# A change to a kernel

A Trainium2 kernel in raw Bass. Each change is traced through the code before it is run; then its result is given, and at the end why.

## The inputs

From the reference program:

~~~python
kernel_name = 'mk_prb_d1_jaxref_r8_b3a478'
_drawn_inputs = setup_inputs
def setup_inputs(seed: int=0):
    np.random.seed(seed)
    _w = jnp.asarray
    def _L0_attn_setup():
        import jax, jax.numpy as jnp
        import numpy as np
        B, N, D_MODEL, H, D_HEAD = (1, 256, 128, 16, 64)
        A0, A1, LIM = (1.0, 1.0, 1.0)
        def _fastmax_causal_p1(q, k, v):
            qn = jnp.max(jnp.linalg.norm(q, axis=-1), axis=-1)[..., None, None]
            kn = jnp.max(jnp.linalg.norm(k, axis=-1), axis=-1)[..., None, None]
            q = LIM * q / qn
            k = LIM * k / kn
            n = q.shape[2]
            kv = jnp.cumsum(k[..., :, None] * v[..., None, :], axis=2)
            num = A0 * jnp.cumsum(v, axis=2) + A1 * jnp.einsum('bhnd,bhnde->bhne', q, kv)
            ksum = jnp.cumsum(k, axis=2)
            den = A0 * jnp.arange(1, n + 1, dtype=q.dtype) + A1 * jnp.einsum('bhnd,bhnd->bhn', q, ksum)
            return num / den[..., None]
        key = jax.random.key(seed)
        ks = jax.random.split(key, 6)
        s = 1.0 / np.sqrt(D_MODEL).astype(np.float32)
        return {'X': jax.random.normal(ks[0], (B, N, D_MODEL), jnp.float32), 'Wq': jax.random.normal(ks[1], (H * D_HEAD, D_MODEL), jnp.float32) * s, 'Wk': jax.random.normal(ks[2], (H * D_HEAD, D_MODEL), jnp.float32) * s, 'Wv': jax.random.normal(ks[3], (H * D_HEAD, D_MODEL), jnp.float32) * s, 'Wo': jax.random.normal(ks[4], (D_MODEL, H * D_HEAD), jnp.float32) * s, 'bo': jnp.zeros((D_MODEL,), jnp.float32)}
    _L0_attn_in = _L0_attn_setup()
    def _L0_ffn_setup():
        import jax, jax.numpy as jnp
        import numpy as np
        NUM_EXPERTS = 8
        TOP_K = 2
        B, T, D, F = (4, 256, 128, 352)
        key = jax.random.key(seed)
        ks = jax.random.split(key, 5)
        return {'x': jax.random.normal(ks[0], (B, T, D), dtype=jnp.float32), 'router_w': jax.random.normal(ks[1], (D, NUM_EXPERTS), dtype=jnp.float32) * 0.02, 'gate_proj': jax.random.normal(ks[2], (NUM_EXPERTS, D, F), dtype=jnp.float32) * 0.02, 'up_proj': jax.random.normal(ks[3], (NUM_EXPERTS, D, F), dtype=jnp.float32) * 0.02, 'down_proj': jax.random.normal(ks[4], (NUM_EXPERTS, F, D), dtype=jnp.float32) * 0.02}
    _L0_ffn_in = _L0_ffn_setup()
    _d = {'L0_attn_X': _L0_attn_in['X'], 'L0_attn_Wq': _L0_attn_in['Wq'], 'L0_attn_Wk': _L0_attn_in['Wk'], 'L0_attn_Wv': _L0_attn_in['Wv'], 'L0_attn_Wo': _L0_attn_in['Wo'], 'L0_attn_bo': _L0_attn_in['bo'], 'L0_ffn_router_w': _L0_ffn_in['router_w'], 'L0_ffn_gate_proj': _L0_ffn_in['gate_proj'], 'L0_ffn_up_proj': _L0_ffn_in['up_proj'], 'L0_ffn_down_proj': _L0_ffn_in['down_proj']}
    _x0 = _d['L0_attn_X']
    _d['L0_attn_X'] = jax.random.normal(jax.random.fold_in(jax.random.key(seed), 1), (8, 1024, 128), dtype=_x0.dtype)
    del _x0
    return _d
def setup_inputs(seed=0):
    import zlib
    import numpy as np
    out = dict(_drawn_inputs(seed))
    spreads = {'L0_attn_bo': (0.0, 0.42)}
    factors = {'L0_ffn_router_w': 8.0,
     'L0_ffn_gate_proj': 8.0,
     'L0_ffn_up_proj': 8.0,
     'L0_ffn_down_proj': 8.0,
     'L0_attn_Wq': 8.0,
     'L0_attn_Wk': 8.0}
    for name, (base, spread) in spreads.items():
        noise = np.random.default_rng([zlib.crc32(name.encode()), seed]).standard_normal(out[name].shape)
        drawn = base * np.exp(spread * noise) if base else spread * noise
        out[name] = jnp.asarray(drawn.astype(out[name].dtype))
    for name, factor in factors.items():
        out[name] = (out[name] * factor).astype(out[name].dtype)
    return out
~~~

## The kernel

This version passes the check below. Parts that the changes do not touch are left out, as marked.

~~~python
import numpy as np
import concourse.bass as bass
from concourse import mybir
from contextlib import ExitStack
B, N, D = 8, 1024, 128
H, DH = 16, 64
E, F = 8, 352
P = 128
C = B * N // P
CB = N // P
HP = H // 2
NCP = CB // 2
# ... lines 13 to 26 stand in the diff
XR = 2 * CB
NB = 8
PIECES = [(b, 0, CB) for b in range(B - 1)] + [(B - 1, 0, CB // 2), (B - 1, CB // 2, CB)]
EPS = 1e-5
def build(nc, x, wkq, wv, wo, bo, rw, gate_up_w, down_head, down_tail, out):
    f32, f32r, bf16 = mybir.dt.float32, mybir.dt.float32r, mybir.dt.bfloat16
    i32 = mybir.dt.int32
    ALU, ACT, AX = mybir.AluOpType, mybir.ActivationFunctionType, mybir.AxisListType
    xs_d = nc.dram_tensor("sorted_tokens", (SLOTS, ROW), f32, kind="Internal").ap()
    ys_d = nc.dram_tensor("expert_rows", (K2 * B * N + SPARE * P, D), f32, kind="Internal").ap()
    ctx = ExitStack()
    with ctx:
        at = [nc.sbuf_base]
        def place(name, shape, dt=f32, size=4):
            n = size
            for d in shape[1:]:
                n *= d
            t = nc.alloc_sbuf_tensor_at(name, shape, dt, offset=at[0])
            at[0] += -(-n // 32) * 32
            return t
        at[0] = -(-at[0] // 32) * 32
        xa = place("xa", [P, C, D])
        ident = place("ident", [P, P])
        WoT = place("WoT", [P, HP, D])
        bob = place("bob", [P, D])
        causal = place("causal", [P, DH])
        before, ones = place("before", [P, P], bf16, 2), place("ones", [P, P], bf16, 2)
        nsel, psel = place("nsel", [P, 32]), place("psel", [P, P])
        fmask, floor = place("fmask", [P, 4]), place("floor", [P, 1])
        negf = place("negf", [P, 2])
# ... lines 57 to 63 stand in the diff
        onesf = place("onesf", [P, SUB])
        tile_e, tile_r = place("tile_e", [P, TILES + 3], i32), place("tile_r", [P, TILES + 3], i32)
        bns, mv = place("bns", [P, CB, 6]), place("mv", [P, CB, 2])
        tv, tr, tt = place("tv", [P, CB]), place("tr", [P, CB]), place("tt", [P, CB])
        L, L2, eqw = place("L", [P, 2, CB, E]), place("L2", [P, CB, E]), place("eqw", [P, CB, E])
        oh = place("oh", [P, K2, CB, E])
# ... lines 70 to 81 left out
        cq, R = place("cq", [P, 2]), place("R", [P, 4, 2])
        cvec = place("cvec", [P, HP])
        cntf = place("cntf", [P, 2])
        VC = place("VC", [P, 2, HP, V1], bf16, 2)
        sel = place("sel", [P, SUB, DH], bf16, 2)
        over_w = at[0]
        Wh, Wl = place("Wh", [P, 2 * H * DH], f32r), place("Wl", [P, 2 * H * DH], f32r)
        sq = place("sq", [P, 4, 512])
        over_x = at[0]
        xTh, xTl = place("xTh", [P, NCP, 2, P], f32r), place("xTl", [P, NCP, 2, P], f32r)
        wvraw = place("wvraw", [P, H * DH])
        at[0] += 4 * 3 * NCP * P - 2560
        Wvh, Wvl = place("Wvh", [P, H * DH], f32r), place("Wvl", [P, H * DH], f32r)
        xn = place("xn", [P, XR, ROW])
        shared = at[0]
        ks = place("ks", [P, NCP, HP, 2 * P])
        qs = place("qs", [P, NCP, HP, 2 * P])
        over_v = at[0]
        vaug = place("vaug", [P, 2, 2, HP, V1])
        A_at = at[0]
        A = place("A", [P, 2, 2, HP, DH])
# ... lines 103 to 105 left out
        num_at = at[0]
        num = place("num", [P, HP, 2, DH])
        numT = place("numT", [P, HP, P])
        yv = place("yv", [P, HP, DH])
        rden = place("rden", [P, 2, 2, 4])
        end_att = at[0]
        at[0] = over_w
        gu = place("gu", [P, E, 2, F])
        assert at[0] <= over_x
# ... lines 115 to 134 stand in the diff
        ge = place("ge", [P, TILES + 2, E])
        iot = place("iot", [P, TILES + 2])
        tef = place("tef", [P, TILES + 2])
        rowf = place("rowf", [P, TILES + 2])
        assert at[0] <= shared + 4 * 2 * P * HP * 2
        at[0] = shared + 4 * 2 * P * HP * NCP
# ... lines 141 to 146 stand in the diff
        end4 = at[0]
        assert max(end_att, end4) <= nc.sbuf_usable_end, (end_att, end4, nc.sbuf_usable_end)
        bank = [ctx.enter_context(nc.psum_tensor(f"bank{n}", [P, 512], f32)) for n in range(NB)]
        sems = {}
        def sem(name):
            sems[name] = ctx.enter_context(nc.semaphore(name))
            return sems[name]
        s_pass = sem("s_pass")
        x_in, w_in = [sem(f"x_in{n}") for n in range(B)], [sem(f"w_in{n}") for n in range(5)]
        s_pool, s_const, s_late = sem("s_pool"), sem("s_const"), sem("s_late")
        s_chain, s_bs, s_stat, s_sqrt, s_rs = sem("s_chain"), sem("s_bs"), sem("s_stat"), sem("s_sqrt"), sem("s_rs")
        s_wh, s_wl, s_wrl, s_wvh, s_wvl = sem("s_wh"), sem("s_wl"), sem("s_wrl"), sem("s_wvh"), sem("s_wvl")
        z_tail = sem("z_tail")
        n_xn = sem("n_xn")
        a_x, a_l, a_f, a_n, a_vc, a_c, a_r, a_KT, a_S, a_D, a_I, a_N, a_V, a_T, a_O = (
            sem(f"a_{n}") for n in ("x", "l", "f", "n", "vc", "c", "r", "KT", "S", "D", "I", "N", "V", "T", "O"))
        e_xh, e_xs, e_L, e_f, e_sq, e_mx, e_xsr, e_vcf, e_vc, e_R, e_c, e_rk, e_kn, e_A, e_st, e_rd, e_num, e_v, e_nT, e_y = (
            sem(f"e_{n}") for n in ("xh", "xs", "L", "f", "sq", "mx", "xsr", "vcf", "vc", "R", "c", "rk", "kn", "A", "st",
                                    "rd", "num", "v", "nT", "y"))
        e_n1 = sem("e_n1")
        s_mx, s_croot, s_mm, s_exp, s_rows = sem("s_mx"), sem("s_croot"), sem("s_mm"), sem("s_exp"), sem("s_rows")
        e_q0, e_q, r_slot, r_pad = sem("e_q0"), sem("e_q"), sem("r_slot"), sem("r_pad")
        c_m = [sem("c_m0"), sem("c_m1")]
# ... lines 170 to 180 stand in the diff
        def ev(n, c, k=0):
            return n * (c + AHEAD) + k + 1
# ... lines 183 to 190 stand in the diff
            return 3 if b < B - 1 else 1
        def uses_x(G):
# ... lines 193 to 281 left out
        def pbank(*job):
            return bank[AT[job] % NB]
# ... lines 284 to 309 left out
        def _(sp):
            sp.dma_start(xa[:, 0:CB, :], x[0]).then_inc(x_in[0], 16)
            sp.dma_start(wraw[:, 0:H * DH], wkq[:, 0:H * DH]).then_inc(w_in[0], 16)
            sp.dma_start(wraw[:, H * DH:2 * H * DH], wkq[:, H * DH:2 * H * DH]).then_inc(w_in[1], 16)
            sp.dma_start(rwf[:], rw).then_inc(w_in[2], 16)
            sp.dma_start(xa[:, CB:2 * CB, :], x[1]).then_inc(x_in[1], 16)
            sp.dma_start(wvraw[:], wv).then_inc(w_in[3], 16)
            sp.dma_start(WoT[:], wo).then_inc(w_in[4], 16)
            sp.dma_start(bob[:], bo.rearrange("(a d) -> a d", a=1).broadcast_to([P, D])).then_inc(w_in[4], 16)
            for n in range(2, B):
                sp.dma_start(xa[:, n * CB:(n + 1) * CB, :], x[n]).then_inc(x_in[n], 16)
            sp.wait_ge(s_blank, 2)
            sp.dma_start(xs_d[E * CAP:SLOTS, :].rearrange("(t p) d -> p t d", p=P), blank[:]).then_inc(z_tail, 16)
            sp.wait_ge(a_n, 2 * B * NCP)
            for n in range(E):
# ... lines 325 to 331 stand in the diff
            sp.dma_start(dn[0:F - 2 * P, 2], down_tail).then_inc(f_dn, 16)
            for k in range(K2):
# ... lines 334 to 357 stand in the diff
                for k in range(K2):
                    rows = ys_d[(b + B * k) * N:(b + B * k + 1) * N, :].rearrange("(p c) d -> p c d", p=P)
                    sp.dma_start(er[:, b % OB, k, lo:hi], rows[:, lo:hi, :]).then_inc(o_in[n], 16)
            for s in range(OB):
                sp.wait_ge(o_out[s], 16 * sum(b % OB == s for b, lo, hi in PIECES))
        @block.gpsimd
        def _(pool):
            pool.memset(ident[:], 0.0).then_inc(s_pool, 1)
            pool.wait_ge(s_pool, 1)
            pool.affine_select(out=ident[:], in_=ident[:], compare_op=ALU.not_equal, fill=1.0,
                               base=0, pattern=[[-1, P]], channel_multiplier=1).then_inc(s_const, 1)
            pool.wait_ge(s_wl, 2)
            for t, v in ((blank[:], 0.0), (psel[:], 0.0), (sel[:], 0.0), (tri[:], 1.0), (before[:], 1.0), (ones[:], 1.0),
                         (onesf[:], 1.0), (first[:], 1.0),
                         (xsr[:], 0.0), (pre[:, 0:1], 0.0), (vaug[:, :, :, :, DH:V1], 1.0), (xn[:, :, D:ROW], 0.0)):
                pool.memset(t, v).then_inc(s_pool, 1)
            pool.wait_ge(s_pool, 13)
            pool.iota(blank[:, :, DST], pattern=[[P, TAIL]], base=K2 * B * N + E * P, channel_multiplier=1,
                      allow_small_or_imprecise_dtypes=True).then_inc(s_blank, 2)
            pool.affine_select(out=tri[:], in_=tri[:], compare_op=ALU.is_ge, fill=0.0,
                               base=0, pattern=[[1, P]], channel_multiplier=-1).then_inc(s_late, 1)
            pool.affine_select(out=before[:], in_=before[:], compare_op=ALU.is_gt, fill=0.0,
                               base=0, pattern=[[1, P]], channel_multiplier=-1).then_inc(s_late, 1)
            pool.iota(ord8[:], pattern=[[-1, E]], base=E, channel_multiplier=0,
                      allow_small_or_imprecise_dtypes=True).then_inc(s_late, 1)
            pool.iota(run[:], pattern=[[CAP, E]], base=0, channel_multiplier=0,
                      allow_small_or_imprecise_dtypes=True).then_inc(s_late, 1)
            pool.iota(iop[:], pattern=[[0, 1]], base=0, channel_multiplier=1,
                      allow_small_or_imprecise_dtypes=True).then_inc(s_late, 1)
            pool.iota(cntf[:, 0:1], pattern=[[0, 1]], base=0, channel_multiplier=DH,
                      allow_small_or_imprecise_dtypes=True).then_inc(s_late, 1)
            pool.iota(meta[:].rearrange("p (b c) k m -> p b c k m", b=B)[:, :, :, :, 0],
                      pattern=[[N, B], [1, CB], [B * N, K2]], base=0, channel_multiplier=CB,
                      allow_small_or_imprecise_dtypes=True).then_inc(s_late, 1)
            pool.memset(first[:, :, 0:1], 0.0).then_inc(s_late, 1)
            pool.iota(dump[:], pattern=[[P, RT]], base=K2 * B * N, channel_multiplier=1).then_inc(s_late, 1)
            pool.wait_ge(s_late, 9)
            for g in range(4):
                pool.affine_select(out=psel[:], in_=psel[:], compare_op=ALU.not_equal, fill=1.0, base=-32 * g,
                                   pattern=[[-1, 2], [0, DH]], channel_multiplier=1).then_inc(s_late, 1)
                pool.wait_ge(s_late, 10 + g)
            for n in range(6):
                pool.affine_select(out=sel[:], in_=sel[:], compare_op=ALU.not_equal, fill=1.0,
                                   base=-(DH * (n // 3) + SUB * (n % 3)), pattern=[[-1, SUB], [0, DH]],
                                   channel_multiplier=1).then_inc(s_late, 1)
# ... lines 403 to 415 left out
            def within(step, n):
                if n == 0:
                    pool.wait_ge(a_N, 2 * step + 1)
                if n == 1:
                    pool.wait_ge(a_V, min(2 * (step + 2) + 2, 2 * C))
                if n == 2:
                    pool.wait_ge(a_O, step)
                if n == 3:
                    pool.wait_ge(a_D, 2 * (step + 1) + 2)
                if n == 4:
                    pool.wait_ge(a_T, step + 1)
            for b in range(B):
                pool.wait_ge(r_slot, b + 1)
                if b == 0:
                    pool.wait_ge(z_tail, 16)
                if b == B - 1:
                    pool.wait_ge(a_N, 2 * (b * CB + 1) + 2)
                    pool.memset(blank2[:], 0.0).then_inc(s_blank, 1)
                    pool.wait_ge(s_blank, 3)
                    pool.iota(blank2[:, :, DST], pattern=[[P, E]], base=K2 * B * N, channel_multiplier=1,
                              allow_small_or_imprecise_dtypes=True).then_inc(s_blank, 1)
                    pool.iota(iot[:], pattern=[[1, TILES + 2]], base=0, channel_multiplier=0,
                              allow_small_or_imprecise_dtypes=True).then_inc(s_blank, 1)
                    pool.wait_ge(s_blank, 5)
                    step = C - CB + 2
                    for c in range(3):
                        within(step, (0, 1, 3)[c])
                        put_meta(b * CB + c, 0)
                        scatter(b * CB + c, 0)
                        if c > 0:
# ... lines 446 to 460 stand in the diff
                        put_meta(b * CB + c, 0)
                        scatter(b * CB + c, 0)
                        within(step + 3 + (n + 1) // 5, (n + 1) % 5)
                        second(b * CB + c - 1)
                    second(C - 1)
                    continue
                for c in range(CB):
                    g = b * CB + c
                    if b < B - 2:
                        step = b * CB + 4 + c
                        pool.wait_ge(a_N, 2 * step + 1)
                    else:
                        step = b * CB + 4 + c // 2
                        if c % 2 == 0:
                            pool.wait_ge(a_N, 2 * step + 1)
                        else:
                            pool.wait_ge(a_f, 8 * (NCP * (b + 1) + step % CB // 2) + 4 * (step % 2) + 2)
                    put_meta(g, 0)
                    scatter(g, 0)
                    if c > 0:
                        if b < B - 2 or c % 2 == 0:
                            pool.wait_ge(a_D, 2 * (step + 1) + 2)
                        else:
                            pool.wait_ge(a_T, step + 1)
# ... lines 485 to 513 stand in the diff
            def normalise(g):
                b = g // CB
# ... lines 516 to 518 left out
                act.activation(xn[:, g % XR, 0:D], xa[:, g, :], ACT.Identity,
                               scale=rstd[:, g % XR:g % XR + 1], bias=nmr[:, g % XR:g % XR + 1]).then_inc(n_xn, 1)
            def x_hi(G):
                act.wait_ge(a_x, G + 1)
                act.activation(xTh[:, G % NCP].rearrange("p c i -> p (c i)"), pbank("x", G)[:, 0:2 * P], ACT.Copy).then_inc(e_xh, 1)
            def square(G, f):
# ... lines 525 to 528 left out
                src = ks if f < 4 else qs
# ... lines 530 to 592 left out
            for g in range(C):
# ... lines 594 to 633 left out
                if b == B - 1 and c in (5, 6):
                    if c == 5:
                        act.wait_ge(a_N, 2 * (g - 1) + 2)
                        act.wait_ge(f_te, 1)
                    for e in range(4 * (c - 5), 4 * (c - 5) + 4):
                        act.wait_ge(f_w[e], 16)
# ... lines 640 to 671 stand in the diff
                ins.then_inc(s_chain, 1)
                dve.wait_ge(s_chain, links[0])
            def rsqrt(dst, val, root, tmp):
                link(dve.reciprocal(dst, root))
                link(dve.tensor_tensor(tmp, dst, dst, ALU.mult))
                link(dve.tensor_tensor(tmp, tmp, val, ALU.mult))
                link(dve.tensor_scalar(tmp, tmp, -0.5, 1.5, ALU.mult, ALU.add))
# ... lines 679 to 751 left out
                dve.tensor_copy(cvec[:], pbank("C", b)[:, 0:HP]).then_inc(e_c, 1)
# ... lines 753 to 758 left out
                    dve.scalar_tensor_tensor(A[:, g % 2, par], pbank("S", g, par)[:].rearrange("p (h i) -> p h i", i=DH), 1.0,
                                             causal[:].unsqueeze(1).broadcast_to([P, HP, DH]), ALU.add, ALU.mult).then_inc(e_A, 1)
            def heads(g):
                for hg in range(2):
# ... lines 763 to 766 left out
                    for par in range(2):
# ... lines 768 to 773 left out
                        for t in range(2):
                            last = dve.tensor_tensor(num[halves(t), 4 * hg:4 * hg + 4, 1, :], v[halves(1 - t), :, 0:DH],
                                                     rden[halves(1 - t), hg, 1].unsqueeze(2).broadcast_to([DH, 4, DH]), ALU.mult)
                            last.then_inc(e_num if t == 1 else e_n1, 1)
            def state(g):
                b, c = g // CB, g % CB
                for t in range(1 if c == CB - 1 else 2):
                    for hg in range(2):
# ... lines 782 to 788 left out
                        else:
                            if t == 1:
                                dve.wait_ge(e_st, st_no(b, c, 0, hg))
                            dve.tensor_tensor(new, d, st[:, s % 4, hs, :].rearrange("p h e -> p (h e)"), ALU.add).then_inc(e_st, 1)
            def attended(g):
                dve.wait_ge(a_O, g + 1)
                dve.tensor_tensor(xa[:, g, :], pbank("O", g)[:, 0:D], xa[:, g, :], ALU.add).then_inc(e_y, 1)
            def add_bias(b):
                if b == 0:
                    dve.wait_ge(w_in[4], 32)
                dve.wait_ge(n_xn, CB * (b + 1))
                xb = xa[:, b * CB:(b + 1) * CB, :]
# ... lines 801 to 810 stand in the diff
                link(dve.tensor_tensor(eqw[:], src, best[:].unsqueeze(2).broadcast_to(bc), ALU.is_equal))
                link(dve.tensor_tensor(eqw[:], eqw[:], ord8[:].unsqueeze(1).broadcast_to(bc), ALU.mult))
# ... lines 813 to 815 left out
            def choose_first(b):
# ... lines 817 to 827 left out
                dve.sem_inc(s_mm, 1)
# ... lines 829 to 836 left out
            def place_rows(b):
                dve.wait_ge(a_r, b + 1)
                cs = slice(b * CB, (b + 1) * CB)
                src = pbank("R", b)
                link(dve.tensor_tensor(t8[:], src[:, 0:E], run[:], ALU.add))
                dve.tensor_tensor(run[:], src[:, E:2 * E], run[:], ALU.add).then_inc(e_rk, 1)
                link(dve.tensor_tensor(incl[:], incl[:], t8[:].unsqueeze(2).broadcast_to([P, E, CB]), ALU.add))
                for k in range(K2):
                    links[0] += 1
                    dve.tensor_tensor(posn[:, k], oh[:, k], incl[:].rearrange("p e c -> p c e"), ALU.mult).then_inc(s_chain, 1)
# ... lines 847 to 852 left out
                link(dve.tensor_tensor(wtop[:, 1], wtop[:, 0], mm[:], ALU.mult))
                dve.tensor_copy(meta[:, cs, :, 1], wtop[:].rearrange("p k c -> p c k")).then_inc(r_slot, 1)
            def pads_of():
                dve.wait_ge(e_rk, B)
                links[0] += 1
# ... lines 858 to 878 stand in the diff
            for t, v in ((nsel, 0.0), (fmask, 0.0), (floor, 1.0), (negf, -1.0)):
                links[0] += 1
# ... lines 881 to 950 left out
            for g in range(C):
# ... lines 952 to 1005 left out
                    if c == 2:
                        choose_second()
                if b == B - 1 and c == 2:
                    pads_of()
                if b == B - 1 and c == 3:
                    dve.wait_ge(s_blank, 5)
                    tiles_of()
                if b == B - 1 and c == 4:
# ... lines 1014 to 1020 stand in the diff
                if b == B - 1 and c >= 6:
                    for e in range(6 * (c - 6), 6 if c == 6 else E):
# ... lines 1023 to 1044 stand in the diff
                if b >= OB and lo == 0:
                    dve.wait_ge(o_out[s], 16)
                o_ = ot[:, s, lo:hi]
                link(dve.tensor_tensor(o_, er[:, s, 0, lo:hi], xa[:, b * CB + lo:b * CB + hi, :], ALU.add))
# ... lines 1049 to 1057 stand in the diff
                return pe.matmul(dst, ah, bl, start=False, stop=stop)
            def transpose_x(G):
                wait_bank(pe, "x", G)
                pe.wait_ge(n_xn, 2 * G + 2)
                for i in range(2):
                    last = pe.transpose(pbank("x", G)[:, P * i:P * i + P], xn[:, (2 * G + i) % XR, 0:D], ident[:])
                last.then_inc(a_x, 1)
            def fill(G, f):
# ... lines 1066 to 1071 left out
                for i in range(2):
                    w = slice(P * (2 * f + i), P * (2 * f + i) + P)
                    last = split3(pbank("f", G, f)[:, 2 * P * i:2 * P * i + 2 * P].rearrange("p (c i) -> p c i", c=2),
# ... lines 1075 to 1238 left out
            for g in range(C):
# ... lines 1240 to 1280 left out
                    if c % 2 == 0:
                        logits(G)
# ... lines 1283 to 1289 stand in the diff
            expert_reg = [pe.alloc_register(f"expert{n}") for n in range(4)]
            def load_expert(i, r):
                pe.reg_load(expert_reg[r % 4], tile_e[0:1, bass.ds(i + 2, 1)])
            def tile_expert(r):
# ... lines 1294 to 1341 stand in the diff
    down = a("ffn_down_proj")
    return {
        "x": a("attn_X").reshape(B, CB, P, D).transpose(0, 2, 1, 3),
        "wkq": np.concatenate([a("attn_Wk").T, a("attn_Wq").T], axis=1),
        "wv": a("attn_Wv").reshape(HP, 2, DH, D).transpose(3, 1, 0, 2).reshape(D, H * DH),
        "wo": a("attn_Wo").reshape(D, HP, P).transpose(2, 1, 0),
# ... lines 1348 to 1367 left out
~~~

## The check

Each version is built for the chip and then run in the instruction-level simulator with its race detector on. The run must end, and the outputs must be finite and agree with the reference within bounds. A version can fail by a data race, a semaphore race, a deadlock, NaN or inf, wrong values, a read of memory that it has not written, or a refusal by the build. The simulator fills memory that was never written with NaN and refuses most reads of bytes that still belong to an earlier tile.

## Change 1, to the kernel above

~~~diff
--- before.py
+++ after.py
@@ -13,14 +13,16 @@
 SUB = 2 * CB
 V1 = DH + 1
 K2 = 2
-TILES = K2 * C + E
-TAIL = 10
-CAP = B * N + P
+W = 2 * P
+TILES = K2 * C // 2 + E
+TAIL = 18
+CAP = B * N + W
 SLOTS = E * CAP + TAIL * P
 ROW = D + 4
 DST, WGT = D, D + 1
 SPARE = E + TAIL
 RT = 8
+RD = RT // 2
 OB = 4
 FT = 3
 AHEAD = 8
@@ -57,7 +59,7 @@
         rstd, nmr = place("rstd", [P, XR]), place("nmr", [P, XR])
         slot, meta = place("slot", [P, XR, K2], i32), place("meta", [P, C, K2, 2])
         run, cnt, til, endt, padf = (place(n, [P, E]) for n in ("run", "cnt", "til", "endt", "padf"))
-        cnti, pad = place("cnti", [P, E], i32), place("pad", [P, E], i32)
+        cnti, pad = place("cnti", [P, E], i32), place("pad", [P, 2, E], i32)
         gap = place("gap", [P, E])
         ord8 = place("ord8", [P, E])
         iop, dump = place("iop", [P, 1]), place("dump", [P, RT], i32)
@@ -115,20 +117,18 @@
         at[0] = over_x
         dn = place("dn", [P, FT, E, D])
         xt = place("xt", [P, RT, ROW])
-        xtTh, xtTl = place("xtTh", [P, 2, P], f32r), place("xtTl", [P, 2, P], f32r)
+        xtTh, xtTl = place("xtTh", [P, 2, W], f32r), place("xtTl", [P, 2, W], f32r)
         wdi = place("wdi", [P, RT], i32)
-        sl = place("sl", [P, 2, F])
-        act_ = place("act_", [P, 2, FT * P])
-        aT = place("aT", [P, 2, FT, P])
+        aT = place("aT", [P, 2, FT, W])
         yt = place("yt", [P, RT, D])
         assert at[0] <= shared, (at[0], shared)
         at[0] = A_at
         wraw = place("wraw", [P, 2 * H * DH])
-        at[0] = num_at
+        at[0] = num_at + 4 * HP * 2 * DH
         tri = place("tri", [P, P])
         at[0] = st_at
         blank = place("blank", [P, TAIL, ROW])
-        assert at[0] <= num_at
+        assert at[0] <= num_at + 4 * HP * 2 * DH
         at[0] = shared
         guh = place("guh", [P, E, 2, F], f32r)
         at[0] = shared
@@ -141,6 +141,9 @@
         gul = place("gul", [P, E, 2, F], f32r)
         at[0] = shared + 4 * 2 * P * HP * NCP
         blank2 = place("blank2", [P, E, ROW])
+        at[0] = over_v
+        cw = place("cw", [P, RD, 2, 2, F], f32r)
+        assert at[0] <= num_at
         at[0] = shared
         er = place("er", [P, OB, K2, CB, D])
         ot = place("ot", [P, OB, CB, D])
@@ -170,11 +173,10 @@
         c_out = [[sem(f"c_out{k}{s}") for s in range(2)] for k in range(K2)]
         s_blank = sem("s_blank")
         f_w, f_wh, f_wl = [sem(f"f_w{n}") for n in range(E)], sem("f_wh"), sem("f_wl")
-        f_dn, f_dz = sem("f_dn"), sem("f_dz")
-        f_xt, f_sc = [sem(f"f_xt{n}") for n in range(RT)], [sem(f"f_sc{n}") for n in range(RT)]
-        f_xT, f_xTh, f_xTl, f_wd, f_g, f_u, f_sl, f_act, f_aT, f_aTc, f_y, f_yt = (
-            sem(f"f_{n}") for n in
-            ("xT", "xTh", "xTl", "wd", "g", "u", "sl", "act", "aT", "aTc", "y", "yt"))
+        f_dn, f_cw = sem("f_dn"), [sem(f"f_cw{n}") for n in range(RD)]
+        f_xt, f_sc = [sem(f"f_xt{n}") for n in range(RD)], [sem(f"f_sc{n}") for n in range(RT)]
+        f_xT, f_xTh, f_xTl, f_wd, f_gu, f_sl, f_act, f_y, f_yt = (
+            sem(f"f_{n}") for n in ("xT", "xTh", "xTl", "wd", "gu", "sl", "act", "y", "yt"))
         o_in, o_out = [sem(f"o_in{n}") for n in range(len(PIECES))], [sem(f"o_out{n}") for n in range(OB)]
         o_b = sem("o_b")
         f_ms, f_te = sem("f_ms"), sem("f_te")
@@ -183,8 +185,9 @@
         def start_ahead(eng, *pairs, spare=0):
             for s, n in pairs:
                 eng.sem_inc(s, n * AHEAD - spare)
-        def landed(r):
-            return 1 if r < RT - 2 else 2
+        LANDED = 2
+        def rows_in(t):
+            return min(P, F - P * t)
         def halves(n):
             return slice(DH * n, DH * n + DH)
         def rank_at(b):
@@ -325,7 +328,7 @@
                 if n > 1:
                     sp.wait_ge(a_N, 2 * (C - CB + n - 2) + 2)
                 sp.dma_start(gu[:, n], gate_up_w[:, n]).then_inc(f_w[n], 16)
-            sp.wait_ge(f_dz, 1)
+            sp.wait_ge(a_V, 2 * C)
             sp.dma_start(dn[:, 0], down_head[:, 0]).then_inc(f_dn, 16)
             sp.wait_ge(a_N, 2 * (C - 2) + 2)
             sp.dma_start(dn[:, 1], down_head[:, 1]).then_inc(f_dn, 16)
@@ -334,24 +337,35 @@
                 for s in range(2):
                     sp.wait_ge(c_out[k][s], 16 * (C // 2))
             for r in range(RT):
-                sp.wait_ge(f_sc[r], 16 * landed(r))
+                sp.wait_ge(f_sc[r], 16 * LANDED)
             sp.wait_ge(f_te, 1)
-            sp.wait_ge(f_ms, 3)
+            sp.wait_ge(f_ms, 2)
             tile_reg = [sp.alloc_register(f"row{n}") for n in range(2)]
             def load_tile(i, r):
                 sp.reg_load(tile_reg[r % 2], tile_r[0:1, bass.ds(i, 1)])
-                row = sp.snap(tile_reg[r % 2], min_val=0, max_val=SLOTS - P)
-                sp.dma_start(xt[:, r, :], xs_d[bass.ds(row, P), :]).then_inc(f_xt[r], 16)
+                row = sp.snap(tile_reg[r % 2], min_val=0, max_val=SLOTS - W)
+                sp.dma_start(xt[:, 2 * r:2 * r + 2, :],
+                             xs_d[bass.ds(row, W), :].rearrange("(t p) d -> p t d", p=P)).then_inc(f_xt[r], 16)
+            expert = [sp.alloc_register(f"of_row{n}") for n in range(2)]
+            def load_weights(i, r):
+                sp.reg_load(expert[r % 2], tile_e[0:1, bass.ds(i + 2, 1)])
+                ex = sp.snap(expert[r % 2], min_val=0, max_val=E - 1)
+                for part, w in enumerate((guh, gul)):
+                    sp.dma_start(cw[:, r, part].rearrange("p g f -> p (g f)").bitcast(f32),
+                                 w[:, bass.ds(ex, 1), :, :].rearrange("p a g f -> p (a g f)").bitcast(f32)).then_inc(f_cw[r], 16)
             load_tile(0, 0)
-            with sp.Fori(0, TILES // RT) as i4:
-                for r in range(RT):
-                    i = i4 * RT + r
-                    sp.wait_ge(f_yt, ev(1, i - RT + 1))
-                    sp.wait_ge(f_wd, ev(1, i - RT + 1))
+            sp.wait_ge(a_N, 2 * C)
+            sp.wait_ge(f_wl, E)
+            load_weights(0, 0)
+            with sp.Fori(0, TILES // RD) as i4:
+                for r in range(RD):
+                    i = i4 * RD + r
+                    sp.wait_ge(f_yt, ev(2, i - RD + 1, 1))
                     sp.sem_inc(s_pass, 1)
-                    load_tile(i + 1, (r + 1) % RT)
+                    load_tile(i + 1, (r + 1) % RD)
+                    load_weights(i + 1, (r + 1) % RD)
             for r in range(RT):
-                sp.wait_ge(f_sc[r], 16 * (TILES // RT + landed(r)))
+                sp.wait_ge(f_sc[r], 16 * (TILES // RD + LANDED))
             for n, (b, lo, hi) in enumerate(PIECES):
                 if b >= OB:
                     sp.wait_ge(o_b, b - OB + 1)
@@ -446,15 +460,11 @@
                             within(step, 2 * c)
                             second(b * CB + c - 1)
                     pool.wait_ge(r_pad, 1)
-                    for e in range(E):
-                        within(step + 1 + e // 5, e % 5)
-                        pool.indirect_dma_start(xs_d, bass.IndirectOffsetOnAxis(ap=pad[:, e:e + 1], axis=0),
-                                                blank2[:, e, :], None).then_inc(f_sc[e], 16)
-                    for r in range(RT - 2, RT):
-                        within(step + 2, r - RT + 5)
-                        pool.wait_ge(f_sc[r], 16)
-                        pool.indirect_dma_start(ys_d, bass.IndirectOffsetOnAxis(ap=dump[0:16, r:r + 1], axis=0),
-                                                blank2[0:16, r, 0:D], None).then_inc(f_sc[r], 16)
+                    for n in range(2 * E):
+                        t, ex = n // E, n % E
+                        within(step + 1 + t, ex * 5 // E)
+                        pool.indirect_dma_start(xs_d, bass.IndirectOffsetOnAxis(ap=pad[:, t, ex:ex + 1], axis=0),
+                                                blank2[:, ex, :], None).then_inc(f_sc[ex], 16)
                     for c in range(3, CB):
                         n = 2 * (c - 3)
                         within(step + 3 + n // 5, n % 5)
@@ -485,29 +495,28 @@
                         second(g - 1)
                 pool.wait_ge(a_T, step + 1)
                 second(b * CB + CB - 1)
-            pool.wait_ge(a_V, 2 * C)
-            pool.memset(dn[:, FT - 1], 0.0).then_inc(f_dz, 1)
             for k in range(K2):
                 for s in range(2):
                     pool.wait_ge(c_out[k][s], 16 * (C // 2))
-            pool.memset(act_[:], 0.0).then_inc(f_ms, 1)
             pool.memset(xt[:, RT - 2:RT, D:ROW], 0.0).then_inc(f_ms, 1)
-            pool.memset(aT[:], 0.0).then_inc(f_ms, 1)
-            with pool.Fori(0, TILES // RT) as i4:
-                for r in range(RT):
-                    i = i4 * RT + r
-                    pool.wait_ge(f_sc[r], 16 * (i4 + landed(r)))
-                    pool.wait_ge(f_wd, ev(1, i))
-                    pool.wait_ge(f_yt, ev(1, i))
-                    pool.sem_inc(s_pass, 1)
-                    pool.indirect_dma_start(ys_d, bass.IndirectOffsetOnAxis(ap=wdi[:, r:r + 1], axis=0),
-                                            yt[:, r, :], None).then_inc(f_sc[r], 16)
+            pool.memset(aT[:, 1], 0.0).then_inc(f_ms, 1)
+            with pool.Fori(0, TILES // RD) as i4:
+                for r in range(RD):
+                    i = i4 * RD + r
+                    for h in range(2):
+                        q = 2 * r + h
+                        pool.wait_ge(f_sc[q], 16 * (i4 + LANDED))
+                        pool.wait_ge(f_wd, ev(1, i))
+                        pool.wait_ge(f_yt, ev(2, i, h))
+                        pool.sem_inc(s_pass, 1)
+                        pool.indirect_dma_start(ys_d, bass.IndirectOffsetOnAxis(ap=wdi[:, q:q + 1], axis=0),
+                                                yt[:, q, :], None).then_inc(f_sc[q], 16)
             for r in range(RT):
-                pool.wait_ge(f_sc[r], 16 * (TILES // RT + landed(r)))
+                pool.wait_ge(f_sc[r], 16 * (TILES // RD + LANDED))
         @block.scalar
         def _(act):
-            start_ahead(act, (f_xTh, 1), (f_sl, 1))
-            start_ahead(act, (f_yt, 1), spare=2)
+            start_ahead(act, (f_xTh, 1), (f_sl, FT))
+            start_ahead(act, (f_yt, 2), spare=2)
             def batch_root(b):
                 act.wait_ge(s_stat, b + 1)
                 act.activation(tr[:], tv[:], ACT.Sqrt).then_inc(s_sqrt, 1)
@@ -640,32 +649,39 @@
                         act.activation(guh[:, e], gu[:, e], ACT.Copy).then_inc(f_wh, 1)
             def tile_hi(i, s, src=bank[0]):
                 act.wait_ge(f_xT, ev(1, i))
-                act.wait_ge(f_u, ev(1, i - 2))
-                act.activation(xtTh[:, s, :], src[:, 0:P], ACT.Copy).then_inc(f_xTh, 1)
+                act.wait_ge(f_gu, ev(FT, i - 2, FT - 1))
+                act.activation(xtTh[:, s, :], src[:, 0:W], ACT.Copy).then_inc(f_xTh, 1)
             tile_hi(0, 0, pbank("tile"))
             heads_out(C - 1)
             act.preload_act_table(ACT.Silu)
-            def result(i, r, s, uses):
-                act.wait_ge(f_y, ev(1, i))
-                act.wait_ge(f_sc[r], 16 * uses)
-                act.activation(yt[:, r, :], bank[6 + s][:, 0:D], ACT.Copy, scale=xt[:, r, WGT:WGT + 1]).then_inc(f_yt, 1)
-            with act.Fori(0, TILES // RT) as i4:
-                for r in range(RT):
-                    i, s = i4 * RT + r, r % 2
+            def gate_out(i, s, t):
+                k = rows_in(t)
+                act.wait_ge(f_gu, ev(FT, i, t))
+                if t == 0:
+                    act.wait_ge(f_y, ev(2, i - 2, 1))
+                act.activation(aT[0:k, s, t, :], bank[1 + FT * s + t][0:k, 0:W], ACT.Silu).then_inc(f_sl, 1)
+            def result(i, r, h, uses):
+                q = 2 * r + h
+                act.wait_ge(f_y, ev(2, i, h))
+                act.wait_ge(f_sc[q], 16 * uses)
+                act.activation(yt[:, q, :], bank[7][:, P * h:P * h + P], ACT.Copy, scale=xt[:, q, WGT:WGT + 1]).then_inc(f_yt, 1)
+            with act.Fori(0, TILES // RD) as i4:
+                for r in range(RD):
+                    i, s = i4 * RD + r, r % 2
+                    gate_out(i, s, 0)
+                    gate_out(i, s, 1)
                     tile_hi(i + 1, 1 - s)
-                    act.wait_ge(f_g, ev(1, i))
-                    act.wait_ge(f_act, ev(1, i - 2))
-                    act.activation(sl[:, s, :], bank[1 + s][:, 0:F], ACT.Silu).then_inc(f_sl, 1)
-                    result(i - 2, (r - 2) % RT, s, i4 + 1)
-            result(TILES - 2, RT - 2, 0, TILES // RT + 1)
-            result(TILES - 1, RT - 1, 1, TILES // RT + 1)
+                    gate_out(i, s, 2)
+                    for h in range(2):
+                        result(i - 1, (r - 1) % RD, h, i4 + (1 if r == 0 else 2))
+            for h in range(2):
+                result(TILES - 1, RD - 1, h, TILES // RD + 1)
             for n, (b, lo, hi) in enumerate(PIECES):
                 act.wait_ge(o_b, n + 1)
                 act.dma_start(out[b, :, lo:hi], ot[:, b % OB, lo:hi]).then_inc(o_out[b % OB], 16)
         @block.vector
         def _(dve):
             start_ahead(dve, (f_xTl, 1), (f_wd, 1), (f_act, 1))
-            start_ahead(dve, (f_aTc, 1), spare=1)
             links = [0]
             def link(ins):
                 links[0] += 1
@@ -801,10 +817,11 @@
                 link(dve.tensor_tensor(xb, xb, bob[:].unsqueeze(1).broadcast_to([P, CB, D]), ALU.add))
             def tile_lo(i, s, src=bank[0]):
                 dve.wait_ge(f_xTh, ev(1, i))
-                dve.tensor_tensor(xtTl[:, s, :], src[:, 0:P], xtTh[:, s, :], ALU.subtract).then_inc(f_xTl, 1)
+                dve.tensor_tensor(xtTl[:, s, :], src[:, 0:W], xtTh[:, s, :], ALU.subtract).then_inc(f_xTl, 1)
             def tile_meta(i, r, uses):
-                dve.wait_ge(f_sc[r], 16 * (uses + landed(r)))
-                dve.tensor_copy(wdi[:, r:r + 1], xt[:, r, DST:DST + 1]).then_inc(f_wd, 1)
+                for q in (2 * r, 2 * r + 1):
+                    dve.wait_ge(f_sc[q], 16 * (uses + LANDED))
+                dve.tensor_copy(wdi[:, 2 * r:2 * r + 2], xt[:, 2 * r:2 * r + 2, DST]).then_inc(f_wd, 1)
             bc = [P, CB, E]
             full = [P, TILES + 2, E]
             def first_of(best, src, k):
@@ -858,21 +875,23 @@
                 dve.memset(tile_e[:], 0).then_inc(s_chain, 1)
                 link(dve.scalar_tensor_tensor(cnt[:], ord8[:], float(CAP), run[:], ALU.mult, ALU.add))
                 link(dve.tensor_scalar(cnt[:], cnt[:], -float(E * CAP), None, ALU.add))
-                link(dve.tensor_scalar(til[:], cnt[:], float(P - 1), None, ALU.add))
+                link(dve.tensor_scalar(til[:], cnt[:], float(W - 1), None, ALU.add))
                 link(dve.tensor_copy(cnti[:], til[:]))
-                link(dve.tensor_single_scalar(cnti[:], cnti[:], 7, ALU.logical_shift_right))
+                link(dve.tensor_single_scalar(cnti[:], cnti[:], 8, ALU.logical_shift_right))
                 link(dve.tensor_copy(til[:], cnti[:]))
                 link(dve.tensor_tensor_scan(endt[:], onesf[:, 0:E], til[:], 0.0, ALU.mult, ALU.add))
                 link(dve.tensor_scalar(padf[:], run[:], iop[:, 0:1], None, ALU.add))
-                dve.tensor_copy(pad[:], padf[:]).then_inc(r_pad, 1)
+                link(dve.tensor_copy(pad[:, 0], padf[:]))
+                link(dve.tensor_scalar(padf[:], padf[:], float(P), None, ALU.add))
+                dve.tensor_copy(pad[:, 1], padf[:]).then_inc(r_pad, 1)
             def tiles_of():
-                link(dve.tensor_scalar(gap[:], til[:], -float(P), float(CAP), ALU.mult, ALU.add))
+                link(dve.tensor_scalar(gap[:], til[:], -float(W), float(CAP), ALU.mult, ALU.add))
                 link(dve.tensor_tensor(ge[:], iot[:].unsqueeze(2).broadcast_to(full), endt[:].unsqueeze(1).broadcast_to(full), ALU.is_ge))
                 link(dve.tensor_reduce(tef[:], ge[:], AX.X, ALU.add))
             def rows_of():
                 link(dve.tensor_tensor(ge[:], ge[:], gap[:].unsqueeze(1).broadcast_to(full), ALU.mult))
                 link(dve.tensor_reduce(rowf[:], ge[:], AX.X, ALU.add))
-                link(dve.scalar_tensor_tensor(rowf[:], iot[:], float(P), rowf[:], ALU.mult, ALU.add))
+                link(dve.scalar_tensor_tensor(rowf[:], iot[:], float(W), rowf[:], ALU.mult, ALU.add))
                 link(dve.tensor_copy(tile_r[:, 0:TILES + 2], rowf[:]))
                 link(dve.tensor_scalar(tef[:], tef[:], float(E - 1), None, ALU.min))
                 dve.tensor_copy(tile_e[:, 2:TILES + 2], tef[:, 0:TILES]).then_inc(f_te, 1)
@@ -1014,7 +1033,7 @@
                     rows_of()
                 if b == B - 1 and c == 6:
                     for r in range(RT):
-                        dve.wait_ge(f_sc[r], 16 * landed(r))
+                        dve.wait_ge(f_sc[r], 16 * LANDED)
                 if g == C - 1:
                     tile_lo(0, 0, pbank("tile"))
                     tile_meta(0, 0, 0)
@@ -1023,22 +1042,22 @@
                         dve.wait_ge(f_wh, e + 1)
                         dve.tensor_tensor(gul[:, e], gu[:, e], guh[:, e], ALU.subtract).then_inc(f_wl, 1)
             attended(C - 1)
-            def hidden_out(i, s):
-                dve.wait_ge(f_aT, ev(1, i))
-                dve.wait_ge(f_y, ev(1, i - 2))
-                dve.tensor_copy(aT[:, s].rearrange("p t i -> p (t i)"), bank[5][:, 0:FT * P]).then_inc(f_aTc, 1)
-            dve.wait_ge(f_ms, 3)
-            with dve.Fori(0, TILES // RT) as i4:
-                for r in range(RT):
-                    i, s = i4 * RT + r, r % 2
+            def inner(i, s, t):
+                k = rows_in(t)
+                a_ = aT[0:k, s, t, :]
+                dve.wait_ge(f_sl, ev(FT, i, t))
+                last = dve.tensor_tensor(a_, bank[1 + FT * s + t][0:k, W:2 * W], a_, ALU.mult)
+                if t == FT - 1:
+                    last.then_inc(f_act, 1)
+            dve.wait_ge(f_ms, 2)
+            with dve.Fori(0, TILES // RD) as i4:
+                for r in range(RD):
+                    i, s = i4 * RD + r, r % 2
+                    inner(i, s, 0)
+                    inner(i, s, 1)
                     tile_lo(i + 1, 1 - s)
-                    tile_meta(i + 1, (r + 1) % RT, i4 if r < RT - 1 else i4 + 1)
-                    hidden_out(i - 1, 1 - s)
-                    dve.wait_ge(f_sl, ev(1, i))
-                    dve.wait_ge(f_u, ev(1, i))
-                    dve.wait_ge(f_aT, ev(1, i - 2))
-                    dve.tensor_tensor(act_[:, s, 0:F], bank[3 + s][:, 0:F], sl[:, s, :], ALU.mult).then_inc(f_act, 1)
-            hidden_out(TILES - 1, 1)
+                    tile_meta(i + 1, (r + 1) % RD, i4 if r < RD - 1 else i4 + 1)
+                    inner(i, s, 2)
             for n, (b, lo, hi) in enumerate(PIECES):
                 s = b % OB
                 dve.wait_ge(o_in[n], 16 * K2)
@@ -1049,9 +1068,8 @@
                 dve.tensor_tensor(o_, o_, er[:, s, 1, lo:hi], ALU.add).then_inc(o_b, 1)
         @block.tensor
         def _(pe):
-            start_ahead(pe, (f_xT, 1), (f_g, 1), (f_u, 1))
-            start_ahead(pe, (f_aT, 1), spare=1)
-            start_ahead(pe, (f_y, 1), spare=2)
+            start_ahead(pe, (f_xT, 1), (f_gu, FT))
+            start_ahead(pe, (f_y, 2), spare=2)
             def split3(dst, ah, al, bh, bl, start=True, stop=True):
                 pe.matmul(dst, ah, bh, start=start, stop=False)
                 pe.matmul(dst, al, bh, start=False, stop=False)
@@ -1283,7 +1301,9 @@
                 if g == C - 1:
                     wait_bank(pe, "tile")
                     pe.wait_ge(f_xt[0], 16)
-                    pe.transpose(pbank("tile")[:, 0:P], xt[:, 0, 0:D], ident[:]).then_inc(f_xT, 1)
+                    for h in range(2):
+                        last = pe.transpose(pbank("tile")[:, P * h:P * h + P], xt[:, h, 0:D], ident[:])
+                    last.then_inc(f_xT, 1)
                 turn(g)
             project(C - 1)
             pe.wait_ge(e_y, C)
@@ -1294,48 +1314,49 @@
                 return pe.snap(expert_reg[r % 4], min_val=0, max_val=E - 1)
             def transpose_tile(i, r):
                 pe.wait_ge(f_xTl, ev(1, i - 1))
-                pe.transpose(bank[0][:, 0:P], xt[:, r, 0:D], ident[:]).then_inc(f_xT, 1)
-            def gate_up(i, s, ex, g, free, done):
-                pe.wait_ge(free, ev(1, i - 2))
-                wh = guh[:, bass.ds(ex, 1), g, :].rearrange("p a f -> p (a f)")
-                wl = gul[:, bass.ds(ex, 1), g, :].rearrange("p a f -> p (a f)")
-                split3(bank[1 + 2 * g + s][:, 0:F], xtTh[:, s, :], xtTl[:, s, :], wh, wl).then_inc(done, 1)
-            def transpose_hidden(i, s):
+                for h in range(2):
+                    last = pe.transpose(bank[0][:, P * h:P * h + P], xt[:, 2 * r + h, 0:D], ident[:])
+                last.then_inc(f_xT, 1)
+            def gate_up(i, r, s, t, uses):
+                k = rows_in(t)
+                if t == 0:
+                    pe.wait_ge(f_cw[r], 32 * uses)
+                    pe.wait_ge(f_act, ev(1, i - 2))
+                    pe.wait_ge(f_xTl, ev(1, i))
+                for g in range(2):
+                    wh, wl = (cw[:, r, part, g, P * t:P * t + k] for part in range(2))
+                    last = split3(bank[1 + FT * s + t][0:k, W * g:W * g + W], wh, wl, xtTh[:, s, :], xtTl[:, s, :])
+                last.then_inc(f_gu, 1)
+            def down_(i, s, ex):
                 pe.wait_ge(f_act, ev(1, i))
-                pe.wait_ge(f_aTc, ev(1, i - 1))
-                for t in range(FT):
-                    last = pe.transpose(bank[5][:, P * t:P * t + P], act_[:, s, P * t:P * t + P], ident[:])
-                last.then_inc(f_aT, 1)
-            def down_(i, s, ex):
-                pe.wait_ge(f_aTc, ev(1, i))
-                pe.wait_ge(f_yt, ev(1, i - 2))
-                for t in range(FT):
-                    last = pe.matmul(bank[6 + s][:, 0:D], aT[:, s, t, :], dn[:, t, bass.ds(ex, 1), :].rearrange("p a f -> p (a f)"),
-                                     start=(t == 0), stop=(t == FT - 1))
-                last.then_inc(f_y, 1)
-            pe.wait_ge(f_ms, 3)
+                pe.wait_ge(f_yt, ev(2, i - 2 + 1, 1))
+                for h in range(2):
+                    for t in range(FT):
+                        k = rows_in(t)
+                        last = pe.matmul(bank[7][:, P * h:P * h + P], aT[0:k, s, t, P * h:P * h + P],
+                                         dn[0:k, t, bass.ds(ex, 1), :].rearrange("p a f -> p (a f)"),
+                                         start=(t == 0), stop=(t == FT - 1))
+                    last.then_inc(f_y, 1)
+            pe.wait_ge(f_ms, 2)
             pe.wait_ge(f_te, 1)
-            for n in (-2, -1, 0):
+            for n in (-1, 0):
                 load_expert(n, n)
             pe.wait_ge(f_wl, E)
             pe.wait_ge(f_dn, 48)
-            with pe.Fori(0, TILES // RT) as i4:
-                ex2, ex1 = tile_expert(-2), tile_expert(-1)
-                for r in range(RT):
-                    i, s = i4 * RT + r, r % 2
+            with pe.Fori(0, TILES // RD) as i4:
+                ex1 = tile_expert(-1)
+                for r in range(RD):
+                    i, s = i4 * RD + r, r % 2
                     ex = tile_expert(r)
-                    pe.wait_ge(f_xTl, ev(1, i))
-                    gate_up(i, s, ex, 0, f_sl, f_g)
-                    pe.wait_ge(f_xt[(r + 1) % RT], 16 * (i4 + 1) if r < RT - 1 else 16 * (i4 + 2))
-                    transpose_tile(i + 1, (r + 1) % RT)
-                    transpose_hidden(i - 1, 1 - s)
-                    gate_up(i, s, ex, 1, f_act, f_u)
+                    gate_up(i, r, s, 0, i4 + 1)
+                    gate_up(i, r, s, 1, i4 + 1)
+                    pe.wait_ge(f_xt[(r + 1) % RD], 16 * (i4 + 1) if r < RD - 1 else 16 * (i4 + 2))
+                    transpose_tile(i + 1, (r + 1) % RD)
+                    gate_up(i, r, s, 2, i4 + 1)
                     load_expert(i + 1, r + 1)
-                    down_(i - 2, s, ex2)
-                    ex2, ex1 = ex1, ex
-            transpose_hidden(TILES - 1, 1)
-            for n in (TILES - 2, TILES - 1):
-                down_(n, n % 2, tile_expert(n))
+                    down_(i - 1, 1 - s, ex1)
+                    ex1 = ex
+            down_(TILES - 1, 1, tile_expert(TILES - 1))
 def laid_out(inputs):
     def a(name):
         return np.asarray(inputs["L0_" + name])
~~~

### Trace

1. The diff, in order.
   - Constants: W=256, TILES=72, TAIL=18, CAP=8448, SLOTS=69888, RD=4.
   - `pad` gains an axis of 2.
   - `xtTh`, `xtTl` and `aT` widen; `sl` and `act_` go.
   - `tri` moves 4096 bytes to `numT`; `blank` may grow into `num`.
   - New `cw` starts at `over_v`.
   - Semaphores: f_gu (3 per tile), f_y and f_yt (2 per tile) and f_cw (32 per load); LANDED=2.
   - SP adds `load_weights`, and its f_wd wait goes.
   - Pool issues 16 pad scatters and two scatters per tile.
   - ACT, DVE and PE are rewritten: bank 0 for the transpose, banks 1 to 6 for gate and up, bank 7 for both halves of the down product.

2. Tile count and rows. Expert counts sum to 16384, so used tiles number 64 to 71, below TILES=72. `load_tile(i + 1)` reaches index 72. With 64 used tiles its row is E*CAP + 8*256, and 256 rows from there end at E*CAP+2304, which is SLOTS. `tile_r` has 75 columns with 74 written. An expert of 8192 rows plus 256 pads fits in CAP=8448. The index arithmetic holds.

3. Space. Below `shared`, the pair xtTh/xtTl goes from 2048 to 4096 bytes, aT from 3072 to 6144, and sl and act_ release 5888: a net fall of 768. `cw` is 4*2*2*352*4 = 22528 bytes. vaug (8320) and A (8192) leave 6016 to be found in the unprinted lines before `num_at`; an st of [P,4,HP,V1] would be 8320. The assert depends on that unseen size.

4. Does `blank` (18*132*4 = 9504 bytes) collide with `num`? Its DMA is z_tail, and `num` is first written in `heads(0)`. The printed lines show only Pool waiting on z_tail; DVE's wait that protects `st` stands in left-out code. It stays open and carries no weight. `tri` at `numT` is written only after `num` is written and transposed, so it is later than the old overwrite.

5. Pads. Run by hand, t=0 uses step 59 with n from 0 to 4, and t=1 uses step 60 with n up to 4, ending on `a_T` 61. The removed code also ended at step 60, n=4. DVE's `wait_ge(f_sc[r], 16 * LANDED)` at c=6 therefore depends on nothing later than before. Each f_sc[ex] reaches 32 before the loop.

6. Pad destinations. Both pads of an expert send `blank2[:, ex, :]`, whose DST is K2*B*N + 128*ex + p. With 50 real rows in a last tile, half 0 has pads p=0..77, while half 1 has p=78..127 and then p=0..77 again. Pool waits on different semaphores, `f_sc[q]` for q=2r and 2r+1, so two indirect DMAs write the same ys_d rows with no wait between them. The DMA page of the Trainium skill orders DMAs only by completion semaphore. The values land in rows nobody reads, yet these are unordered writes; whether the detector resolves individual indices is not shown.

7. Semaphore offsets. ev(2,0,0)=17. ACT adds 14 ahead to f_yt, then `result(-1)` adds 2 to make 16, and tile 0 makes 17. f_y is alike through `down_(-1)`, which reads memset `aT[:, 1]` and waits f_act 8, already met. f_gu and f_sl begin at 24, and ev(3,0,0)=25. f_sc: `result(i-1)` at r=0 needs 16*(i4+1), at r>0 16*(i4+2), and the last 16*19, each matching Pool's prior scatter. ACT's first wait of 16 follows SP's wait for 32 through f_cw and f_gu.

8. Slot reuse in mid loop. At i=10, SP loads tile 11 into slot 3 after f_yt for tile 7, half 1. That follows f_y(7), f_act(7), every f_gu of tile 7 and DVE's earlier `tile_meta(7)`. The dropped f_wd wait is covered by this chain. `wdi` waits for both f_sc counts. No circular wait appears: gate_up(i) precedes down_(i-1), and ACT's t=0 wait is on the earlier down_(i-2).

9. Banks 0 to 6. ACT reads bank 0 after f_xT, DVE after f_xTh, and PE rewrites it after f_xTl. For banks 1 to 6, f_gu follows both halves of the bank, ACT reads before f_sl, DVE after, and PE returns after f_act(i-2). Contraction sizes 128, 128 and 96 match `dn[0:k]`, and bank use is 512 columns. These banks are serialized.

10. Bank 7. `down_` loops over h: three matmuls into `bank[7][:, 0:128]`, then `last.then_inc(f_y, 1)`, then three into `bank[7][:, 128:256]`. ACT's `result(i, r, 0, uses)` waits only `ev(2, i, 0)`, the first increment, then reads `bank[7][:, 0:128]`. For tile 0 that is f_y 17, while PE still has the h=1 matmuls to run with no wait in between. Could ACT be held until 18? Its other wait is `f_sc[q]`, which concerns a past scatter, so no. The Trainium skill's PSUM page says a TensorE write and a ScalarE read in one bank and quadrant collide even at disjoint columns. All four quadrants are shared here, so this is an unordered bank conflict on every tile. The old code alternated `bank[6 + s]` and had a single increment per product.

11. The end of the loop. At i=71 SP issues `load_weights(72, 0)`, reading `tile_e` column 74 (memset to 0), so the DMA reads `guh[:, 0]` and `gul[:, 0]`. PE's largest wait on f_cw[0] is 32*18=576, while the 19th load brings 608; no printed line waits for it. SP then waits only f_sc and loads `er[:, 0, k]`, placed at `shared`, the same bytes as `guh[:, 0]`. No semaphore wait orders that write after the read, and the shared queue is likely no substitute. The spare xt load is different: PE waits f_xt[0] up to 16*19.

12. Forecast. The loop counts, slot reuse and space arithmetic close where printed. Two unordered pairs remain: bank 7 (ACT reading half 0 while PE writes half 1) and the repeated dump rows; the last weight load against `er` is unwaited. Bank 7 is met earliest, in the first tiles, and the weight load is a plain overlap at the end. The failure expected is a data race; the doubt is how finely the detector treats bank and DMA order.

Verdict before the run: it fails with a data race (chance of passing: 24 in 100).

### Result

The version failed with a data race.

~~~text
PsumBankConflict: PSUM bank conflict (core 0): Activation READ(bank7) and the earlier PE WRITE(bank7) both use PSUM bank 7, partitions 0-31, and nothing orders them: the earlier instruction is PE instruction #13444 and engine Activation is only synchronized with PE instructions through #13441.
Prior Instruction I-24166 :  PE Matmult out=[dt.float32@bank7_set+128:[[512, 128], [1, 128]]] in=[dt.float32@dn_136_set:R[PE_tmp_24161][[3072, 96], [1, 128]], dt.float32@aT_141_set+1408:[[1536, 96], [1, 128]]] start_tensor_calc=False stop_tensor_calc=True tile_size=(128, 128) tile_position=(0, 0)  update:S[f_y]++1
Current Instruction I-3919 : ACT Activation wait:S[f_sc6]>=R[Activation_tmp_3916] out=[dt.float32@yt_142_set+768:[[1024, 128], [1, 128]]] in=[dt.float32@bank7_set:[[512, 128], [1, 128]], 0, dt.float32@xt_137_set+921:[[1056, 128], [1, 1]], 0] func=ActivationFunctionType.Copy  update:S[f_yt]++1
~~~

## Trying a fix

Step 10's fault: Activation reads bank7 synchronized through #13441, h=0's last matmul, while #13444 closes h=1; f_sc6 marks `result(-1)`. ACT must wait for both products. Steps 6 and 11 name two more pairs with no wait between them: half scatters sharing dump rows, and the spare weight load against `er`.

~~~diff
--- before.py
+++ after.py
@@ -367,4 +367,5 @@
             for r in range(RT):
                 sp.wait_ge(f_sc[r], 16 * (TILES // RD + LANDED))
+            sp.wait_ge(f_cw[0], 32 * (TILES // RD + 1))
             for n, (b, lo, hi) in enumerate(PIECES):
                 if b >= OB:
@@ -509,4 +510,6 @@
                         pool.wait_ge(f_wd, ev(1, i))
                         pool.wait_ge(f_yt, ev(2, i, h))
+                        if h == 1:
+                            pool.wait_ge(f_sc[2 * r], 16 * (i4 + LANDED + 1))
                         pool.sem_inc(s_pass, 1)
                         pool.indirect_dma_start(ys_d, bass.IndirectOffsetOnAxis(ap=wdi[:, q:q + 1], axis=0),
@@ -663,5 +666,5 @@
             def result(i, r, h, uses):
                 q = 2 * r + h
-                act.wait_ge(f_y, ev(2, i, h))
+                act.wait_ge(f_y, ev(2, i, 1))
                 act.wait_ge(f_sc[q], 16 * uses)
                 act.activation(yt[:, q, :], bank[7][:, P * h:P * h + P], ACT.Copy, scale=xt[:, q, WGT:WGT + 1]).then_inc(f_yt, 1)
~~~

Both ACT reads now follow both products, and PE already waits for both f_yt counts before rewriting bank 7. At tile -1 the wait is 16, which `down_(-1)` reaches. The Pool wait counts only a scatter already issued, and f_cw[0] reaches 608 after 19 loads, so neither should deadlock. The main risk is a fault in left-out code or a space overlap that the first race hid. Chance of passing: 77 in 100.

The patched version passed the check.

The run confirms that ACT's wait for `ev(2, i, 1)` closes the bank 7 conflict; half 0's copy can no longer start while half 1 is still being computed. Waiting on h=1 for half 0's scatter costs the overlap of a tile's two scatters; separate dump rows would keep it. That wait is unproven: no run tested it alone, and the patched version was not run on a chip. "f_sc6 marks `result(-1)`" is too narrow: it marks slot 3, half 0, of which tile -1 is the first.

## Why change 1 failed

The deciding rule is the Trainium skill's PSUM page: a TensorE write and a ScalarE read collide in one bank and quadrant, even at disjoint columns. Before the change `bank[6 + s]` and a single increment per product kept writer and reader apart. A chip would raise PSUM_COLLISION when the two overlap and could read wrong data (not run).

The trace in hindsight. The forecast was right. Steps 10 and 12 decided it: bank 7 was met first.

Steps 3 and 4 rested on left-out lines; the build and the passing run raised nothing there.

Step 6's repeated dump rows are now ordered by Pool's wait, but no run shows whether the detector would have flagged them.

Step 11's last weight load is now waited for before `er` is loaded. Its remark on the shared queue needs a finer rule: within one queue of one DMA engine a later packet's write comes after an earlier packet's read, but nothing is ordered across engines, over which both DMAs may be spread.

To carry over. When two results are packed into the same quadrants of one PSUM bank and each half signals separately, check whether the reader of the first half can start while TensorE still writes the second: disjoint columns give no protection.
